# A change to a kernel

A Trainium2 kernel in raw Bass. Each change is traced through the code before it is run; then its result is given, and at the end why.

## The inputs

From the reference program:

~~~python
kernel_name = 'mk_adj_ffn_d1_adj_r2_8a59fe'
~~~

The reference program's inputs, by name, type and shape:

~~~text
x: float32 [8, 2048, 128]
adj: float32 [2048, 2048]
L0_gnn_W: float32 [128, 128]
L0_ffn_router_w: float32 [8, 128]
L0_ffn_w1: float32 [8, 128, 128]
L0_ffn_b1: float32 [8, 128]
L0_ffn_w2: float32 [8, 128, 128]
L0_ffn_b2: float32 [8, 128]
~~~

## The kernel

This version passes the check below. Parts that the changes do not touch are left out, as marked.

~~~python
import concourse.bass as bass
from concourse import mybir
from contextlib import ExitStack
FP32 = mybir.dt.float32
FP32R = mybir.dt.float32r
ALU = mybir.AluOpType
ACT = mybir.ActivationFunctionType
AX = mybir.AxisListType
P = 128
class Plan:
    pass
def wait(eng, semaphore, n):
# ... lines 13 to 16 left out
def gnn_moe_kernel(nc, x, adj, gnn_w, router_w, w1, b1, w2, b2, out):
    B, N, D = x.shape
    E = router_w.shape[0]
    MB = N // P
    CW = 512
    Q = CW // P
    U = 2 * MB
    v = Plan()
    v.x, v.adj, v.gnn_w, v.router_w, v.w1, v.b1, v.w2, v.b2, v.out = x, adj, gnn_w, router_w, w1, b1, w2, b2, out
    v.B, v.N, v.D, v.E, v.MB, v.CW, v.Q, v.U = B, N, D, E, MB, CW, Q, U
# ... lines 27 to 29 left out
    v.z_dram = nc.dram_tensor("z_scratch", (U, P, 2, CW), FP32, kind="Internal").ap()
    v.c_dram = nc.dram_tensor("c_scratch", (U, 3 * E, CW), FP32, kind="Internal").ap()
    v.res_dram = nc.dram_tensor("res_scratch", (U, P, CW), FP32, kind="Internal").ap()
# ... lines 33 to 35 left out
    with ctx:
# ... lines 37 to 47 left out
        def sem(name):
            return ctx.enter_context(nc.semaphore(name))
# ... lines 50 to 58 left out
        v.d_inv = sb("d_inv", [P, MB], FP32)
        v.d_out = sb("d_out", [P, MB], FP32)
# ... lines 61 to 99 left out
        v.x_var = sb("x_var", [P, U, Q], FP32, at)
        v.x_rstd = sb("x_rstd", [P, U, Q], FP32, at)
# ... lines 102 to 115 left out
        T = v.T = 4 * Q
# ... lines 117 to 154 left out
        R = v.R = 4
# ... lines 156 to 188 left out
def project_program(nc, sem, v):
    Q, CW, MB = v.Q, v.CW, v.MB
    ps_x, ps_p = v.banks[4], v.banks[5]
    pr = Plan()
# ... lines 193 to 195 left out
    pr.x_mv_done = x_mv_done = sem("x_mv_done")
# ... lines 197 to 199 left out
    pr.xt_turned = xt_turned = sem("xt_turned")
    pr.xt_copied = xt_copied = sem("xt_copied")
    hw_done = sem("hw_done")
    hw_kept = sem("hw_kept")
    pr.hw_scaled = hw_scaled = sem("hw_scaled")
    y1_made = sem("y1_made")
    y1_hi_done = sem("y1_hi_done")
    pr.y1_lo_done = y1_lo_done = sem("y1_lo_done")
# ... lines 208 to 213 left out
    def load(sp, k):
        h, m = place(k)
        free = k - 3 if k < MB else k - 1
        wait(sp, xt_turned, free)
        wait(sp, x_mv_done, free)
        sp.dma_start(v.x_raw[slot(k)][:, :, :], v.x_units[h, m]).then_inc(x_in[slot(k)], 16)
    def average_w(pe):
        pe.matmul(ps_p[:, 0:P], v.mean_of[:, :], v.gnn_w_sb[:, :], start=True, stop=True).then_inc(w_mean_done, 1)
    def centre_w(dve):
        dve.wait_ge(w_mean_done, 1)
        dve.tensor_tensor(out=v.gnn_w_sb[:, :], in0=v.gnn_w_sb[:, :], in1=ps_p[:, 0:P],
                          op=ALU.subtract).then_inc(w_centred, 1)
    def statistics(dve, k):
        raw = v.x_raw[slot(k)]
        dve.wait_ge(x_in[slot(k)], loads_until(k))
        for q in range(Q):
            dve.bn_stats(out=v.x_stats[:, q, :], in_=raw[:, q, :])
        dve.drain()
        for q in range(Q):
            last = dve.bn_aggr(out=v.x_mv[:, q, :], in_=v.x_stats[:, q, :])
        last.then_inc(x_mv_done, 1)
        dve.wait_ge(x_mv_done, k + 1)
        dve.tensor_scalar(v.x_var[:, k, :], v.x_mv[:, :, 1], v.EPS, None, ALU.add).then_inc(x_var_done, 1)
    def invert(pool, ks):
        a, b = ks[0], ks[-1] + 1
        pool.wait_ge(x_var_done, b)
        pool.tensor_tensor(out=v.x_rstd[:, a:b, :].rearrange("p k q -> p (k q)"),
                           in0=v.x_var[:, a:b, :].rearrange("p k q -> p (k q)"), in1=v.neg_half[:, 0:Q * (b - a)],
                           op=ALU.pow).then_inc(x_rstd_done, b - a)
    def scale_kept(pool, k):
        _, m = place(k)
        pool.wait_ge(x_rstd_done, k + 1)
        pool.wait_ge(hw_kept, k + 1)
        hw = v.hw0[:, m, :].rearrange("p (q f) -> p q f", f=P)
        pool.tensor_tensor(out=hw, in0=hw, in1=v.x_rstd[:, k, :, None].to_broadcast([P, Q, P]),
                           op=ALU.mult).then_inc(hw_scaled, 1)
    def scale_by_d(pool, k):
        _, m = place(k)
        pool.wait_ge(x_rstd_done, k + 1)
        pool.tensor_scalar(v.y_scale[:, m, :], v.x_rstd[:, k, :], v.d_inv[:, m:m + 1], None,
                           ALU.mult).then_inc(y_scale_done, 1)
# ... lines 255 to 280 left out
    def scale(dve, k):
# ... lines 282 to 288 left out
        dve.tensor_tensor(out=v.y1_whole[m][:, :].rearrange("p (q f) -> p q f", f=P),
                          in0=ps_p[:, :].rearrange("p (q f) -> p q f", f=P),
                          in1=v.y_scale[:, m, :, None].to_broadcast([P, Q, P]), op=ALU.mult).then_inc(y1_made, 1)
# ... lines 292 to 300 left out
    pr.load, pr.average_w, pr.centre_w, pr.statistics, pr.invert = load, average_w, centre_w, statistics, invert
    pr.scale_kept, pr.scale_by_d, pr.turn_x, pr.copy_x, pr.project = scale_kept, scale_by_d, turn_x, copy_x, project
    pr.keep, pr.scale, pr.high, pr.low = keep, scale, high, low
    return pr
def stage_program(nc, sem, v):
    MB, Q = v.MB, v.Q
    ps_t = [v.banks[2], v.banks[3]]
    st = Plan()
    diag_done = sem("diag_done")
    st.s_turned = s_turned = sem("s_turned")
    st.hi_made = hi_made = sem("hi_made")
    st.lo_made = lo_made = sem("lo_made")
    st.acc_done = sem("acc_done")
    st.stage_out = [sem(f"stage_out{i}") for i in range(2)]
    def column(u):
        return MB - 1 - u
    def n_groups(u):
        return (column(u) + Q - 1) // Q
    st.groups_before = [sum(n_groups(i) for i in range(u)) for u in range(MB + 1)]
    st.ops_before = [u + st.groups_before[u] for u in range(MB + 1)]
    ops_with = [st.ops_before[u] + 2 + g for u in range(MB) for g in range(n_groups(u))]
# ... lines 322 to 326 left out
    def diagonal(dve, u):
        n = column(u)
        dve.wait_ge(v.deg_step, v.deg_steps_until(n))
        b = block(n, n)
        dve.scalar_tensor_tensor(out=v.s_tri[:, b, :], in0=v.ident[:, :], scalar=v.deg_neg[:, n:n + 1],
                                 in1=v.s_tri[:, b, :], op0=ALU.mult, op1=ALU.add).then_inc(diag_done, 1)
# ... lines 333 to 346 left out
        n, G = column(u), st.groups_before[u] + g
        if G >= 2:
            pe.wait_ge(lo_made, ops_with[G - 2])
        for m in range(Q * g, min(Q * g + Q, n)):
            i = m - Q * g
            last = pe.transpose(ps_t[G % 2][:, i * P:(i + 1) * P], v.s_tri[:, block(n, m), :], v.ident[:, :])
        last.then_inc(s_turned, 1)
    def high_group(act, u, g):
        n, G = column(u), st.groups_before[u] + g
        a, b = Q * g, min(Q * g + Q, n)
        act.wait_ge(s_turned, G + 1)
        act.activation(v.stage[u % 2][:, 0, a:b, :].rearrange("p m f -> p (m f)"), ps_t[G % 2][:, 0:(b - a) * P],
                       ACT.Copy).then_inc(hi_made, 1)
    def low_group(dve, u, g):
        n, G = column(u), st.groups_before[u] + g
        a, b = Q * g, min(Q * g + Q, n)
        dve.wait_ge(hi_made, ops_with[G])
        dve.tensor_tensor(out=v.stage[u % 2][:, 1, a:b, :].rearrange("p m f -> p (m f)"),
                          in0=ps_t[G % 2][:, 0:(b - a) * P],
                          in1=v.stage[u % 2][:, 0, a:b, :].rearrange("p m f -> p (m f)").bitcast(FP32),
                          op=ALU.subtract).then_inc(lo_made, 1)
    st.n_groups, st.diagonal, st.high_direct, st.low_direct = n_groups, diagonal, high_direct, low_direct
    st.turn_group, st.high_group, st.low_group = turn_group, high_group, low_group
    return st
def setup_stage(nc, sem, v):
    E, MB, CW, Q = v.E, v.MB, v.CW, v.Q
    low, up, s_tri, ident = v.low, v.up, v.s_tri, v.ident
    low_in = [sem(f"low_in{i}") for i in range(3)]
    up_in = [sem(f"up_in{i}") for i in range(3)]
    consts_made = sem("consts_made")
    turned = sem("turned")
    summed = v.summed = sem("summed")
    relued = v.relued = sem("relued")
    col_added = sem("col_added")
    col_done = sem("col_done")
# ... lines 382 to 387 stand in the diff
    v.small_loads = 3
# ... lines 389 to 395 stand in the diff
    ps_d = v.banks[7]
    def n_groups(j):
        return j // Q + 1
    first_group = [sum(n_groups(j) for j in ROWS[:r]) for r in range(MB + 1)]
    v.all_groups = first_group[MB]
    def until_row(j):
        return first_group[MB - j]
    def part_of(n):
        return [a <= n < b for a, b in PARTS].index(True)
    v.deg_steps_until = lambda n: STEPS * part_of(n) + 5
    v.deg_steps = STEPS * len(PARTS)
    pr = v.pr = project_program(nc, sem, v)
    st = v.st = stage_program(nc, sem, v)
    def jobs(r):
        return range(job_first[r], job_first[r + 1]) if 0 <= r < MB else range(0)
    def row_part(j, a, b):
        if a < 8:
            return s_tri[:, 16 * a + j:16 * (b - 1) + j + 1:16, :]
        return s_tri[:, 16 * j + a - 120:16 * j + b - 120, :]
    def sync(sp):
# ... lines 416 to 429 stand in the diff
        pool.memset(v.mean_of[:, :], 1.0 / P).then_inc(consts_made, 1)
        pool.memset(v.neg_half[:, :], -0.5).then_inc(consts_made, 1)
        pool.memset(v.col_sum[:, MB - 1, :], 0.0).then_inc(consts_made, 1)
        for e in range(E):
            pool.memset(v.rev_iota[:, :, e:e + 1], float(E - e)).then_inc(consts_made, 1)
        pool.wait_ge(consts_made, 5 + E)
        pool.affine_select(out=ident[:, :], in_=ident[:, :], compare_op=ALU.not_equal, fill=1.0,
                           base=0, pattern=[[-1, P]], channel_multiplier=1).then_inc(consts_made, 1)
        def add_columns(j):
            pool.wait_ge(relued, until_row(j))
            wait(pool, col_added, 14 - j)
            for a, b in ((0, min(j, 8)), (8, j)):
                if b > a:
                    into, row = v.col_sum[:, a:b, :], row_part(j, a, b)
                    if j == MB - 2:
                        last = pool.tensor_copy(into, row)
                    else:
                        last = pool.tensor_tensor(out=into, in0=into, in1=row, op=ALU.add)
            last.then_inc(col_added, 1)
        def root(p):
            a, b = PARTS[p]
            pool.wait_ge(deg_step, STEPS * p + 4)
# ... lines 452 to 468 stand in the diff
            act.dma_start(v.rwt_sb[:, :], v.router_w.rearrange("e d -> d e")).then_inc(small_in, 16)
            act.dma_start(v.b1_sb[:, :], v.b1.rearrange("e h -> h e")).then_inc(small_in, 16)
        def relu(r, j, g):
            n = first_group[r] + g
            act.wait_ge(summed, n + 1)
            row = row_part(j, Q * g, min(Q * g + Q, j + 1))
            act.activation(row, row, ACT.Relu, accum_out=v.deg_low[:, j, g:g + 1]).then_inc(relued, 1)
        def y_high(m):
            act.wait_ge(d_ready, part_of(m) + 1)
            act.wait_ge(pr.hw_scaled, MB - m)
            if m < 8:
                act.wait_ge(summed, first_group[10])
            act.activation(v.y0_hi[:, m, :], v.hw0[:, m, :], ACT.Identity,
# ... lines 482 to 496 stand in the diff
                act.wait_ge(pr.x_mv_done, MB)
                st.high_direct(act, 0)
                for g in range(2):
                    st.high_group(act, 0, g)
# ... lines 501 to 507 stand in the diff
        def turn(r, j, g):
            n = first_group[r] + g
            s = SET[r]
            if g == 0:
                same = [i for i in range(r + 1) if SET[i] == s]
                pe.wait_ge(low_in[s], 16 * len(same))
                if j:
                    pe.wait_ge(up_in[s], 16 * len([i for i in same if ROWS[i]]))
            if n >= 3:
                pe.wait_ge(summed, n - 2)
            for k in range(Q * g, min(Q * g + Q, j + 1)):
                src = up[s][:, k, :] if k < j else low[s][:, j * P:(j + 1) * P]
                i = k - Q * g
                last = pe.transpose(ps_a[n % 3][:, i * P:(i + 1) * P], src, ident[:, :])
            last.then_inc(turned, 1)
        def column_sum(k):
            pe.wait_ge(relued, until_row(MB - 1))
            if part_of(k):
                pe.wait_ge(deg_step, STEPS * (part_of(k) - 1) + 2)
            out = ps_d[:, k:k + 1]
            if k < MB - 1:
                last = pe.matmul(out, s_tri[:, block(MB - 1, k), :], v.one_col[:, :], start=True, stop=(k == MB - 2))
            if k <= MB - 3:
                pe.wait_ge(col_added, 14 - k)
# ... lines 532 to 549 stand in the diff
                    st.turn_group(pe, 0, g)
# ... lines 551 to 556 stand in the diff
        def add(r, j, g):
            n = first_group[r] + g
            s = SET[r]
            dve.wait_ge(turned, n + 1)
            a, b = Q * g, min(Q * g + Q, j + 1)
            dve.tensor_tensor(out=row_part(j, a, b),
                              in0=ps_a[n % 3][:, 0:(b - a) * P].rearrange("p (a f) -> p a f", f=P),
                              in1=low[s][:, a * P:b * P].rearrange("p (a f) -> p a f", f=P),
                              op=ALU.add).then_inc(summed, 1)
        def degrees(p):
            a, b = PARTS[p]
            first = STEPS * p
            dve.wait_ge(relued, until_row(a))
            dve.tensor_reduce(out=v.deg_row[:, a:b], in_=v.deg_low[:, a:b, :], axis=AX.X, op=ALU.add).then_inc(deg_step, 1)
            dve.wait_ge(deg_step, first + 1)
            dve.wait_ge(col_done, MB - a)
            dve.tensor_tensor(out=v.deg_raw[:, a:b], in0=ps_d[:, a:b], in1=v.deg_row[:, a:b], op=ALU.add).then_inc(deg_step, 1)
            dve.wait_ge(deg_step, first + 2)
            dve.tensor_scalar(v.deg_none[:, a:b], v.deg_raw[:, a:b], 0.0, None, ALU.is_le).then_inc(deg_step, 1)
            dve.wait_ge(deg_step, first + 3)
            dve.scalar_tensor_tensor(out=v.deg_safe[:, a:b], in0=v.deg_raw[:, a:b], scalar=0.5, in1=v.deg_none[:, a:b],
# ... lines 578 to 603 stand in the diff
                    st.low_group(dve, 0, g)
# ... lines 605 to 615 stand in the diff
    stage.sync, stage.gpsimd, stage.tensor, stage.scalar, stage.vector = sync, gpsimd, tensor, scalar, vector
    return stage
def graph_stage(nc, sem, v):
    B, E, MB, CW, Q, U, T = v.B, v.E, v.MB, v.CW, v.Q, v.U, v.T
    ident, pr, st = v.ident, v.pr, v.st
    acc = [v.banks[0], v.banks[1]]
    ps_c, ps_z, ps_r = v.banks[4], v.banks[6], v.banks[7]
    acc_done = st.acc_done
    stage_in = [sem(f"stage_in{i}") for i in range(2)]
    evicted = sem("evicted")
    x_res_in = sem("x_res_in")
    x1_done = sem("x1_done")
    mv_done = sem("mv_done")
    var_done = sem("var_done")
    rstd_done = sem("rstd_done")
    z_done = sem("z_done")
    res_done = sem("res_done")
    zt_done = sem("zt_done")
    z_t_done = sem("z_t_done")
    z_hi_done = sem("z_hi_done")
    z_lo_done = sem("z_lo_done")
    logits_done = sem("logits_done")
    logits_copied = sem("logits_copied")
    route_step = sem("route_step")
    shift_done = sem("shift_done")
    exp_done = sem("exp_done")
    gate_done = sem("gate_done")
    gate_turned = sem("gate_turned")
    gate_copied = sem("gate_copied")
    res_out = [sem(f"res_out{h}") for h in range(2)]
    z_out = [sem(f"z_out{h}") for h in range(2)]
    gate_out = [[sem(f"gate_out{h}{i}") for i in range(2)] for h in range(2)]
    v.acc_done = acc_done
    v.half_stores = [[(res_out[h], 16 * MB), (z_out[h], 16 * MB), (gate_out[h][0], 8 * MB), (gate_out[h][1], 8 * MB)]
                     for h in range(2)]
    STEPS_A, STEPS_B = 11, 6
    STEPS = STEPS_A + STEPS_B
    def half(u):
        return u // MB
    def node_block(u):
        return MB - 1 - u if u < MB else u - MB
    def unit(u):
        return MB * half(u) + node_block(u)
# ... lines 659 to 667 stand in the diff
        if u > MB:
            eng.wait_ge(sems[1], 16 * (u - MB))
        elif u > 0:
            eng.wait_ge(sems[0], 16 * u)
    def sync(sp):
        def store_stage(u):
            sp.wait_ge(st.lo_made, st.ops_before[u + 1])
            sp.dma_start(v.s_dram[node_block(u)], v.stage[u % 2][:, :, :, :].bitcast(FP32)).then_inc(st.stage_out[u % 2], 16)
        def load_stage(n):
            s = (n + 1) % 2
            sp.wait_ge(acc_done, MB + n - 1)
            if n == 2:
                for i in range(2):
                    sp.wait_ge(st.stage_out[i], 16 * 7)
            sp.dma_start(v.stage[s][:, :, :, :].bitcast(FP32), v.s_dram[n]).then_inc(stage_in[s], 16)
        def load_x(u):
            wait(sp, x1_done, u)
            sp.dma_start(v.x_res[:, :, :], v.x_units[half(u), node_block(u)]).then_inc(x_res_in, 16)
        def store_unit(u):
            sp.wait_ge(res_done, u + 1)
            sp.dma_start(v.res_dram[unit(u)], v.res[:, :, :].rearrange("p q f -> p (q f)")).then_inc(res_out[half(u)], 16)
            sp.wait_ge(z_hi_done, u + 1)
            sp.wait_ge(z_lo_done, u + 1)
            sp.dma_start(v.z_dram[unit(u)], v.z_hl[:, :, :].bitcast(FP32)).then_inc(z_out[half(u)], 16)
        v.store_unit = store_unit
        sp.wait_ge(v.summed, v.all_groups)
        for u in range(U):
            if MB < u + 1 < U and node_block(u + 1) >= 2:
                load_stage(node_block(u + 1))
            if u < MB - 2:
                store_stage(u)
            load_x(u)
            for k in jobs(u + 1):
                pr.load(sp, k)
            if u == MB + 4:
                sp.wait_ge(acc_done, MB)
# ... lines 704 to 708 left out
    def tensor(pe):
        S_AT = (2, 4, 10, 13)
        def turn_z(u):
# ... lines 712 to 716 left out
        def route(u):
# ... lines 718 to 723 left out
        def turn_gate(u):
# ... lines 725 to 729 left out
        def between(u, i):
            ahead = u + 1 < MB
            ks = jobs(u)
            if ks and i in (1, 5):
                wait(pe, gate_copied, gates_before[u])
                pr.turn_x(pe, ks[i // 4])
            if ks and i in (6, 9):
                pr.project(pe, ks[i // 9])
            if ahead and i in S_AT and S_AT.index(i) < st.n_groups(u + 1):
                st.turn_group(pe, u + 1, S_AT.index(i))
            if i in (8, 11) and gates_in(u):
                if ks:
                    pe.wait_ge(pr.xt_copied, ks[1] + 1)
                turn_gate(gates_in(u)[i // 11])
            if u and i == 12:
                turn_z(u - 1)
            if u and i == 15:
                route(u - 1)
        pe.wait_ge(v.relued, v.all_groups)
        for u in range(U):
            h = half(u)
            if h == 0:
                s = u % 2
                pe.wait_ge(st.lo_made, st.ops_before[u + 1])
                order = range(MB - 1, -1, -1)
            else:
                s = (u + 1) % 2
                if node_block(u) >= 2:
                    pe.wait_ge(stage_in[s], 16 * (node_block(u) // 2))
                order = range(MB)
            wait(pe, evicted, u - 1)
            out = acc[u % 2]
            for i, m in enumerate(order):
                if u == 0:
                    pe.wait_ge(v.y_lo_done, MB - m)
                if u == MB:
                    pe.wait_ge(pr.y1_lo_done, m + 1)
                y_hi, y_lo = (v.y0_hi[:, m, :], v.y0_lo[:, m, :]) if h == 0 else (v.y1[m][:, 0, :], v.y1[m][:, 1, :])
                s_hi, s_lo = v.stage[s][:, 0, m, :], v.stage[s][:, 1, m, :]
                pe.matmul(out[:, :], s_hi, y_hi, start=(i == 0), stop=False)
                pe.matmul(out[:, :], s_hi, y_lo, start=False, stop=False)
                last = pe.matmul(out[:, :], s_lo, y_hi, start=False, stop=(i == MB - 1))
# ... lines 772 to 778 stand in the diff
            act.wait_ge(acc_done, u + 1)
            wait(act, res_done, u)
            n = node_block(u)
            act.activation(v.x1[:, :, :].rearrange("p q f -> p (q f)"), acc[u % 2][:, :], ACT.Relu,
                           scale=v.d_out[:, n:n + 1]).then_inc(evicted, 1)
        def copy_z(u):
            act.wait_ge(zt_done, u + 1)
            wait(act, logits_done, u)
            wait(act, z_lo_done, u)
            act.activation(v.z_t[:, :], ps_z[:, :], ACT.Copy).then_inc(z_t_done, 1)
            landed(act, z_out, u)
            act.wait_ge(z_t_done, u + 1)
            act.activation(v.z_hl[:, 0, :], v.z_t[:, :], ACT.Copy).then_inc(z_hi_done, 1)
        def exps(batch):
            act.wait_ge(shift_done, batch + 1)
            act.activation(v.expo[:, :, :], v.shifted[:, :, :], ACT.Exp).then_inc(exp_done, 1)
        def copy_gate(u):
            i = u % 2
            act.wait_ge(gate_turned, u + 1)
            if u >= MB + 2:
                act.wait_ge(gate_out[1][i], 16 * ((u - MB) // 2))
            elif u >= 2:
                act.wait_ge(gate_out[0][i], 16 * (u // 2))
            act.activation(v.gate_t[i][:, :], ps_c[0:3 * E, :], ACT.Copy).then_inc(gate_copied, 1)
            act.wait_ge(gate_copied, u + 1)
            act.dma_start(v.c_dram[unit(u)], v.gate_t[i][:, :]).then_inc(gate_out[half(u)][i], 16)
        def store_last(u):
            act.wait_ge(res_done, u + 1)
            act.dma_start(v.res_dram[unit(u)], v.res[:, :, :].rearrange("p q f -> p (q f)")).then_inc(res_out[1], 16)
# ... lines 808 to 821 stand in the diff
                if ks and g < 2:
                    pr.copy_x(act, ks[g])
                if ks and g >= 2:
                    pr.high(act, ks[g - 2])
                if g == 2:
                    for w in gates_in(u)[0:1]:
                        copy_gate(w)
                if ahead and g < st.n_groups(u + 1):
                    st.high_group(act, u + 1, g)
            for w in gates_in(u)[1:2]:
# ... lines 832 to 841 stand in the diff
            pool.wait_ge(var_done, u + 1)
            pool.tensor_tensor(out=v.rstd[:, :], in0=v.var_eps[:, :], in1=v.neg_half[:, 0:Q],
                               op=ALU.pow).then_inc(rstd_done, 1)
            pool.wait_ge(rstd_done, u + 1)
            wait(pool, zt_done, u)
            for q in range(Q):
                last = pool.tensor_scalar(v.z[:, q, :], v.x1[:, q, :], v.mv[:, q, 0:1], v.rstd[:, q:q + 1],
                                          ALU.subtract, ALU.mult)
            last.then_inc(z_done, 1)
            pool.wait_ge(z_done, u + 1)
            landed(pool, res_out, u)
            pool.tensor_tensor(out=v.res[:, :, :], in0=v.x1[:, :, :], in1=v.z[:, :, :], op=ALU.add).then_inc(res_done, 1)
        for u in range(U):
            if u:
                finish_unit(u - 1)
            if jobs(u + 1):
                pr.invert(pool, jobs(u + 1))
                for k in jobs(u + 1):
                    pr.scale_by_d(pool, k)
            if u == MB + 5:
                v.weights_low(pool)
        finish_unit(U - 1)
    def vector(dve):
        def mid(u):
            dve.wait_ge(evicted, u + 1)
            dve.wait_ge(x_res_in, 16 * (u + 1))
            dve.tensor_tensor(out=v.x1[:, :, :], in0=v.x1[:, :, :], in1=v.x_res[:, :, :], op=ALU.add).then_inc(x1_done, 1)
            dve.wait_ge(x1_done, u + 1)
            for q in range(Q):
                dve.bn_stats(out=v.stats[:, q, :], in_=v.x1[:, q, :])
            dve.drain()
            wait(dve, z_done, u)
            for q in range(Q):
                last = dve.bn_aggr(out=v.mv[:, q, :], in_=v.stats[:, q, :])
            last.then_inc(mv_done, 1)
# ... lines 877 to 888 left out
        def pick(batch):
            first = STEPS * batch
            dve.wait_ge(logits_copied, 4 * batch + 4)
            for n, (values, chosen) in enumerate(((v.logits, v.is_1st), (v.others, v.is_2nd))):
                k = first + 6 * n
                dve.tensor_reduce(out=v.top[:, :], in_=values[:, :, :], axis=AX.X, op=ALU.max).then_inc(route_step, 1)
                dve.wait_ge(route_step, k + 1)
                if n == 0:
                    wait(dve, exp_done, batch)
                    dve.tensor_tensor(out=v.shifted[:, :, :], in0=values[:, :, :], in1=spread(v.top),
                                      op=ALU.subtract).then_inc(shift_done, 1)
                dve.tensor_tensor(out=v.same[:, :, :], in0=values[:, :, :], in1=spread(v.top),
                                  op=ALU.is_equal).then_inc(route_step, 1)
                dve.wait_ge(route_step, k + 2)
                dve.tensor_tensor(out=v.key[:, :, :], in0=v.same[:, :, :], in1=v.rev_iota[:, :, :],
                                  op=ALU.mult).then_inc(route_step, 1)
                dve.wait_ge(route_step, k + 3)
                dve.tensor_reduce(out=v.top_key[:, :], in_=v.key[:, :, :], axis=AX.X, op=ALU.max).then_inc(route_step, 1)
                dve.wait_ge(route_step, k + 4)
                dve.tensor_tensor(out=chosen[:, :, :], in0=v.key[:, :, :], in1=spread(v.top_key),
                                  op=ALU.is_equal).then_inc(route_step, 1)
                dve.wait_ge(route_step, k + 5)
                if n == 0:
                    dve.scalar_tensor_tensor(out=v.others[:, :, :], in0=chosen[:, :, :], scalar=-3.0e38, in1=values[:, :, :],
                                             op0=ALU.mult, op1=ALU.add).then_inc(route_step, 1)
                    dve.wait_ge(route_step, k + 6)
        def weigh(batch):
            first = STEPS * batch + STEPS_A
            dve.tensor_tensor(out=v.same[:, :, :], in0=v.is_1st[:, :, :], in1=v.is_2nd[:, :, :],
                              op=ALU.add).then_inc(route_step, 1)
            dve.wait_ge(exp_done, batch + 1)
            dve.tensor_reduce(out=v.sum_all[:, :], in_=v.expo[:, :, :], axis=AX.X, op=ALU.add)
            dve.wait_ge(route_step, first + 1)
            dve.tensor_tensor(out=v.picked[:, :, :], in0=v.expo[:, :, :], in1=v.same[:, :, :],
                              op=ALU.mult).then_inc(route_step, 1)
            dve.wait_ge(route_step, first + 2)
            dve.tensor_reduce(out=v.sum_top[:, :], in_=v.picked[:, :, :], axis=AX.X, op=ALU.add).then_inc(route_step, 1)
            dve.wait_ge(route_step, first + 3)
            dve.scalar_tensor_tensor(out=v.guarded[:, :], in0=v.sum_all[:, :], scalar=1e-12, in1=v.sum_top[:, :],
                                     op0=ALU.mult, op1=ALU.max).then_inc(route_step, 1)
            dve.wait_ge(route_step, first + 4)
            dve.reciprocal(v.inv_top[:, :], v.guarded[:, :]).then_inc(route_step, 1)
            dve.wait_ge(route_step, first + 5)
            gate, high, low = (v.gate_parts[:, :, i * E:(i + 1) * E] for i in range(3))
            wait(dve, gate_turned, 4 * batch)
            dve.tensor_tensor(out=gate, in0=v.picked[:, :, :], in1=spread(v.inv_top), op=ALU.mult).then_inc(route_step, 1)
            dve.wait_ge(route_step, first + 6)
            dve.tensor_copy(high.bitcast(FP32R), gate)
            dve.drain()
            dve.tensor_tensor(out=low.bitcast(FP32R), in0=gate, in1=high, op=ALU.subtract).then_inc(gate_done, 1)
        for u in range(U):
            ahead = u + 1 < MB
            ks = jobs(u)
# ... lines 942 to 948 stand in the diff
                    st.low_group(dve, u + 1, g)
                if ks and g < 2:
# ... lines 951 to 965 stand in the diff
    stage.sync, stage.gpsimd, stage.tensor, stage.scalar, stage.vector = sync, gpsimd, tensor, scalar, vector
    return stage
def graph_tail(parts, t):
    for part, u in parts.get(t, []):
        part(u)
def expert_stage(nc, sem, v):
    E, MB, CW, Q, U, R = v.E, v.MB, v.CW, v.Q, v.U, v.R
    ps_h = [v.banks[2], v.banks[3]]
    ps_o = [v.banks[0], v.banks[1]]
    ps_t = v.banks[5]
    LAG = 3
    weights_in = [sem(f"weights_in{i}") for i in range(2)]
    b2_in = sem("b2_in")
    b2_placed = sem("b2_placed")
    w_hi_made = sem("w_hi_made")
    w_lo_made = sem("w_lo_made")
    z_in = [sem(f"z_in{i}") for i in range(2)]
    c_in = [sem(f"c_in{i}") for i in range(2)]
    c_all_in = [sem(f"c_all_in{i}") for i in range(4)]
    r_in = [sem(f"r_in{i}") for i in range(2)]
    h_done = sem("h_done")
    gelu_done = sem("gelu_done")
    gated_done = sem("gated_done")
    hi_done = sem("hi_done")
    lo_done = sem("lo_done")
    o_done = sem("o_done")
    ot_copied = sem("ot_copied")
    o_turned = sem("o_turned")
    fin_done = sem("fin_done")
    stored = [sem(f"stored{i}") for i in range(2)]
    def load_weights(sp):
        sp.dma_start(v.w_raw[:, 0, :, :], v.w1.rearrange("e d h -> d e h")).then_inc(weights_in[0], 16)
        sp.dma_start(v.w_raw[:, 1, :, :], v.w2.rearrange("e h d -> h e d")).then_inc(weights_in[1], 16)
        for i in range(2):
            sp.dma_start(v.b2_raw[i * E:(i + 1) * E, :], v.b2).then_inc(b2_in, 16)
    def weights_high(act):
# ... lines 1002 to 1018 left out
    def over_units(eng, body):
        for s in range(2):
            body(0, s, s)
        with eng.Fori(1, U // 2) as h:
            for s in range(2):
                body(h, s, 2 * h + s)
    def sync(sp):
        def body(h, s, u):
# ... lines 1027 to 1029 left out
            if known and u == 1:
                sp.wait_ge(v.acc_done, U - 1)
            unit_gates = v.c_dram[bass.ds(u, 1)]
            for half in range(2):
                first = half * E // 2
                wait(sp, gated_done, E * (u - 2) + first + E // 2 if not known else 0)
                sp.dma_start(v.c_all[s][:, first:first + E // 2, :],
                             unit_gates[:, first:first + E // 2, :].rearrange(
# ... lines 1038 to 1061 left out
    def gpsimd(pool):
# ... lines 1063 to 1069 left out
        for s in range(2):
            pool.wait_ge(stored[s], 16 * (U // 2))
    def tensor(pe):
# ... lines 1073 to 1101 left out
        def body(h, s, u):
            known = isinstance(u, int)
            for e in range(E):
# ... lines 1105 to 1111 left out
                if known:
                    graph_tail(v.tail_tensor, E * u + e)
        over_units(pe, body)
        for e in range(E - LAG, E):
            down_product(1, U - 1, e)
        turn_out(U - 1)
    def scalar(act):
# ... lines 1119 to 1133 left out
        def body(h, s, u):
            known = isinstance(u, int)
            for e in range(E):
# ... lines 1137 to 1143 left out
                if known:
                    graph_tail(v.tail_scalar, E * u + e)
        over_units(act, body)
        high(U - 1, E - 1)
        copy_out(U - 1, 1)
    def vector(dve):
        def scale(u, s, e):
# ... lines 1151 to 1155 left out
            dve.tensor_tensor(out=v.gated[e % R][:, :], in0=v.c_all[s][:, e, :], in1=v.act_h[e % R][:, :],
                              op=ALU.mult).then_inc(gated_done, 1)
# ... lines 1158 to 1179 left out
        low(U - 1, E - 1)
        finish(U - 1, 1)
# ... lines 1182 to 1199 left out
~~~

## The check

Each version is built for the chip and then run in the instruction-level simulator with its race detector on. The run must end, and the outputs must be finite and agree with the reference within bounds. A version can fail by a data race, a semaphore race, a deadlock, NaN or inf, wrong values, a read of memory that it has not written, or a refusal by the build. The simulator fills memory that was never written with NaN and refuses most reads of bytes that still belong to an earlier tile. The race detector takes semaphore waits and drains, with what follows from them, as order. Queue order serves between TensorE's matmuls and transposes, except in the row-tile case below; on another engine it does not order a compute instruction's write after an earlier compute instruction's read, whatever the distance. It also counts as data races, when nothing orders them, two engines on one PSUM bank and 32-partition quadrant, reads included; two matmuls from different row tiles of one tiling mode into one bank and quadrant; and two Pool instructions in which different Q7 cores both read or both write the same 16 partitions, the cores being counted from each operand's start partition. A wait on an engine's compute instruction covers its earlier compute instructions. Most reads of SBUF or PSUM bytes last written under another tensor's name are refused, padding included.

## Change 1, to the kernel above

~~~diff
--- before.py
+++ after.py
@@ -382,6 +382,7 @@
     zeroed = sem("zeroed")
     deg_step = v.deg_step = sem("deg_step")
     d_ready = v.d_ready = sem("d_ready")
+    d_out_made = v.d_out_made = sem("d_out_made")
     y_hi_done = sem("y_hi_done")
     y_lo_done = v.y_lo_done = sem("y_lo_done")
     small_in = v.small_in = sem("small_in")
@@ -389,7 +390,7 @@
     ROWS = list(range(MB - 1, -1, -1))
     SET = [r % 3 if r < 12 else 1 + r % 2 for r in range(MB)]
     PARTS = [(8, 16), (3, 8), (0, 3)]
-    STEPS = 6
+    STEPS = 5
     JOBS = [2, 2, 2, 2, 1, 1, 1, 1, 1, 1, 1, 1, 0, 0, 0, 0]
     job_first = [sum(JOBS[:r]) for r in range(MB + 1)]
     ps_a = [v.banks[0], v.banks[1], v.banks[6]]
@@ -416,14 +417,14 @@
         for r, j in enumerate(ROWS):
             s = SET[r]
             before = [i for i in range(r) if SET[i] == s]
+            for k in jobs(r):
+                pr.load(sp, k)
             if before:
                 sp.wait_ge(summed, first_group[before[-1] + 1])
             sp.dma_start(low[s][:, 0:(j + 1) * P], v.adj[j * P:(j + 1) * P, 0:(j + 1) * P]).then_inc(low_in[s], 16)
             if j:
                 sp.dma_start(up[s][:, 0:j, :],
                              v.adj[0:j * P, j * P:(j + 1) * P].rearrange("(i p) n -> p i n", p=P)).then_inc(up_in[s], 16)
-            for k in jobs(r):
-                pr.load(sp, k)
     def gpsimd(pool):
         pool.memset(ident[:, :], 0.0).then_inc(consts_made, 1)
         pool.memset(v.one_col[:, :], 1.0).then_inc(consts_made, 1)
@@ -452,17 +453,21 @@
             pool.tensor_tensor(out=v.d_inv[:, a:b], in0=v.deg_safe[:, a:b], in1=v.neg_half[:, a:b],
                                op=ALU.pow).then_inc(d_ready, 1)
         for r, j in enumerate(ROWS):
-            if jobs(r):
-                pr.invert(pool, jobs(r))
             if 1 <= j <= MB - 2:
                 add_columns(j)
-            for k in jobs(r - 3):
-                pr.scale_kept(pool, k)
+            if r in (2, 4, 8, 12):
+                first = 4 * (2, 4, 8, 12).index(r)
+                pr.invert(pool, range(first, first + 4))
             if r == 9:
                 root(0)
+            if r in (10, 11, 12, 13):
+                for k in range(2 * (r - 10), 2 * (r - 10) + 2):
+                    pr.scale_kept(pool, k)
             if r == 14:
                 root(1)
         root(2)
+        for k in range(8, MB):
+            pr.scale_kept(pool, k)
     def scalar(act):
         act.dma_start(v.gnn_w_sb[:, :], v.gnn_w).then_inc(small_in, 16)
         with nc.allow_non_contiguous_dma(reason="small transposed constants"):
@@ -482,15 +487,12 @@
                            scale=v.d_inv[:, m:m + 1]).then_inc(y_hi_done, 1)
         act.wait_ge(zeroed, 1)
         for r, j in enumerate(ROWS):
-            for g in range(n_groups(j)):
-                relu(r, j, g)
-            for k in jobs(r - 1):
+            for k in jobs(r):
                 pr.copy_x(act, k)
                 if k:
                     pr.keep(act, k - 1)
-            if r in (10, 11):
-                for m in range(15 - 4 * (r - 10), 11 - 4 * (r - 10), -1):
-                    y_high(m)
+            for g in range(n_groups(j)):
+                relu(r, j, g)
             if r == 12:
                 pr.keep(act, MB - 1)
                 act.wait_ge(pr.xt_turned, MB)
@@ -501,7 +503,7 @@
             if r == 13:
                 for g in range(2, 4):
                     st.high_group(act, 0, g)
-        for m in range(7, -1, -1):
+        for m in range(MB - 1, -1, -1):
             y_high(m)
     def tensor(pe):
         pe.wait_ge(consts_made, 6 + E)
@@ -532,18 +534,17 @@
             if k != MB - 2:
                 last = pe.matmul(out, v.col_sum[:, k, :], v.one_col[:, :], start=(k == MB - 1), stop=True)
             last.then_inc(col_done, 1)
+        pe.wait_ge(small_in, 16 * v.small_loads)
+        pr.average_w(pe)
         for r, j in enumerate(ROWS):
-            for g in range(n_groups(j)):
-                turn(r, j, g)
-            if r == 1:
-                pe.wait_ge(small_in, 16 * v.small_loads)
-                pr.average_w(pe)
-            for k in jobs(r - 1):
+            for k in jobs(r):
                 pr.turn_x(pe, k)
                 if k:
                     pr.project(pe, k - 1)
-            if j + 1 < MB:
-                column_sum(j + 1)
+            for g in range(n_groups(j)):
+                turn(r, j, g)
+            if j + 2 < MB:
+                column_sum(j + 2)
             if r == 12:
                 pr.project(pe, MB - 1)
                 for g in range(2):
@@ -551,6 +552,7 @@
             if r == 13:
                 for g in range(2, 4):
                     st.turn_group(pe, 0, g)
+        column_sum(1)
         column_sum(0)
     def vector(dve):
         dve.memset(v.deg_low[:, :, :], 0.0).then_inc(zeroed, 1)
@@ -578,26 +580,23 @@
                                      op0=ALU.mult, op1=ALU.add).then_inc(deg_step, 1)
             dve.wait_ge(deg_step, first + 4)
             dve.tensor_scalar(v.deg_neg[:, a:b], v.deg_safe[:, a:b], -2.0, None, ALU.mult).then_inc(deg_step, 1)
-            dve.wait_ge(d_ready, p + 1)
-            dve.tensor_scalar(v.d_out[:, a:b], v.d_inv[:, a:b], -0.5, None, ALU.mult).then_inc(deg_step, 1)
+        def outward():
+            dve.wait_ge(d_ready, len(PARTS))
+            dve.tensor_scalar(v.d_out[:, :], v.d_inv[:, :], -0.5, None, ALU.mult).then_inc(d_out_made, 1)
         def y_low(m):
             dve.wait_ge(y_hi_done, MB - m)
             dve.scalar_tensor_tensor(out=v.y0_lo[:, m, :], in0=v.hw0[:, m, :], scalar=v.d_inv[:, m:m + 1],
                                      in1=v.y0_hi[:, m, :].bitcast(FP32), op0=ALU.mult,
                                      op1=ALU.subtract).then_inc(y_lo_done, 1)
+        pr.centre_w(dve)
         for r, j in enumerate(ROWS):
+            for k in jobs(r):
+                pr.statistics(dve, k)
             for g in range(n_groups(j)):
                 add(r, j, g)
-            if r == 1:
-                pr.centre_w(dve)
-            for k in jobs(r):
-                pr.statistics(dve, k)
-            if r == 9:
+            if r == 10:
                 degrees(0)
                 st.diagonal(dve, 0)
-            if r in (10, 11):
-                for m in range(15 - 4 * (r - 10), 11 - 4 * (r - 10), -1):
-                    y_low(m)
             if r == 12:
                 st.low_direct(dve, 0)
                 for g in range(2):
@@ -605,11 +604,12 @@
             if r == 13:
                 for g in range(2, 4):
                     st.low_group(dve, 0, g)
-            if r == 14:
+            if r == 15:
                 degrees(1)
-        for m in range(7, 2, -1):
+        degrees(2)
+        for m in range(MB - 1, 2, -1):
             y_low(m)
-        degrees(2)
+        outward()
         for m in range(2, -1, -1):
             y_low(m)
     stage = Plan()
@@ -659,9 +659,9 @@
     def jobs(u):
         return [MB + 2 * (u - 8), MB + 2 * (u - 8) + 1] if 8 <= u < MB else []
     def gates_in(u):
-        if u < 6 or (u - 6) % 4 > 1:
+        if u < 7 or (u - 7) % 4 > 1:
             return []
-        first = 4 * ((u - 6) // 4) + 2 * ((u - 6) % 4)
+        first = 4 * ((u - 7) // 4) + 2 * ((u - 7) % 4)
         return [first, first + 1]
     gates_before = [sum(len(gates_in(i)) for i in range(u)) for u in range(U + 1)]
     def landed(eng, sems, u):
@@ -772,7 +772,7 @@
                 if i == MB - 1:
                     last.then_inc(acc_done, 1)
                 between(u, i + 1)
-        v.tail_tensor = {5: [(turn_z, U - 1)], 7: [(route, U - 1)], 12: [(turn_gate, U - 4)], 13: [(turn_gate, U - 3)],
+        v.tail_tensor = {1: [(turn_gate, U - 6)], 2: [(turn_gate, U - 5)], 5: [(turn_z, U - 1)], 7: [(route, U - 1)], 12: [(turn_gate, U - 4)], 13: [(turn_gate, U - 3)],
                          14: [(turn_gate, U - 2)], 15: [(turn_gate, U - 1)]}
     def scalar(act):
         def evict(u):
@@ -808,14 +808,12 @@
             act.wait_ge(z_hi_done, u + 1)
             act.wait_ge(z_lo_done, u + 1)
             act.dma_start(v.z_dram[unit(u)], v.z_hl[:, :, :].bitcast(FP32)).then_inc(z_out[1], 16)
-        act.wait_ge(v.deg_step, v.deg_steps)
+        act.wait_ge(v.d_out_made, 1)
         for u in range(U):
             ahead = u + 1 < MB
             ks = jobs(u)
             if u:
                 evict(u - 1)
-            if u >= 5 and (u - 5) % 4 == 0:
-                exps((u - 5) // 4)
             if ahead:
                 st.high_direct(act, u + 1)
             for g in range(4):
@@ -832,10 +830,12 @@
                 copy_gate(w)
             if u:
                 copy_z(u - 1)
+            if u >= 5 and u % 4 == 1:
+                exps((u - 5) // 4)
             if u == MB + 5:
                 v.weights_high(act)
         evict(U - 1)
-        v.tail_scalar = {6: [(copy_z, U - 1)], 8: [(store_last, U - 1)], 9: [(exps, 7)], 13: [(copy_gate, U - 4)],
+        v.tail_scalar = {2: [(copy_gate, U - 6)], 3: [(copy_gate, U - 5)], 6: [(copy_z, U - 1)], 8: [(store_last, U - 1)], 9: [(exps, 7)], 13: [(copy_gate, U - 4)],
                          14: [(copy_gate, U - 3)], 15: [(copy_gate, U - 2), (copy_gate, U - 1)]}
     def gpsimd(pool):
         def finish_unit(u):
@@ -942,7 +942,8 @@
             if u:
                 mid(u - 1)
             if ahead:
-                st.diagonal(dve, u + 1)
+                if u == 0:
+                    st.diagonal(dve, 1)
                 st.low_direct(dve, u + 1)
             for g in range(4):
                 if ahead and g < st.n_groups(u + 1):
@@ -951,15 +952,17 @@
                     pr.scale(dve, ks[g])
                 if ks and g >= 2:
                     pr.low(dve, ks[g - 2])
+                if g == 1 and u >= 5 and u % 4 == 1:
+                    pick((u - 5) // 4)
+                if g == 1 and u >= 6 and u % 4 == 2:
+                    weigh((u - 6) // 4)
             for k in jobs(u + 1):
                 pr.statistics(dve, k)
+            if u + 2 < MB:
+                st.diagonal(dve, u + 2)
             if u:
                 z_low(u - 1)
                 copy_logits(u - 1)
-            if u >= 4 and u % 4 == 0:
-                pick(u // 4 - 1)
-            if u >= 5 and u % 4 == 1:
-                weigh((u - 5) // 4)
         mid(U - 1)
         v.tail_vector = {6: [(z_low, U - 1)], 8: [(copy_logits, U - 1), (pick, 7)], 10: [(weigh, 7)]}
     stage = Plan()
~~~

### Trace

1. The diff in order.
- New semaphore `d_out_made`; `STEPS` goes from 6 to 5.
- Setup sync issues the x loads before the adjacency loads.
- Setup Pool inverts four units at r = 2, 4, 8, 12, runs `scale_kept` 0..7 at r = 10..13 and 8..15 after `root(2)`.
- Setup Act does `copy_x`/`keep` at row r before the relus; every `y_high` goes to the end.
- Setup PE runs `average_w` first, turns x before the row, and uses `column_sum(j + 2)`.
- Setup DVE has `centre_w` first, statistics before adds, degrees at r = 10, 15 and the end, and `outward`.
- Graph: `gates_in` is one unit later, gates 26 and 27 go to the tails, Act waits `d_out_made`, and `exps`, `pick`, `weigh`, `diagonal` move.

2. Does `STEPS = 5` match the increments? `degrees` raises reduce 1, raw 2, none 3, safe 4, neg 5, and the sixth (d_out) is gone. `root(p)` waits `STEPS * p + 4`, which is safe. `deg_steps_until` adds 5, which is neg. `column_sum` waits `STEPS * (part - 1) + 2`, which is raw. The counts agree.

3. Who orders `v.d_out`? `outward` waits `d_ready` 3, so all of `d_inv` is written, and writes all 16 columns. Act waits `d_out_made` 1 before any `evict`. Pool's `scale_by_d` also reads `d_inv`, with no direct wait on `d_ready`. It first runs at u = 7, behind `finish_unit(6)`, whose `var_done` wait leads back through DVE `mid` and Act `evicted` to `d_out_made` and so to `d_ready`. Ordered.

4. Bank 7 during degrees. The Trainium skill's PSUM page says two engines on one bank and quadrant collide, reads included. PE issues `column_sum(15)` at j = 13, `column_sum(8)` at j = 6 (r = 9), `column_sum(7)` at r = 10. DVE's `degrees(0)` at r = 10 waits `col_done` 8, exactly columns 15..8, and column 7 waits `deg_step` 2, after the read. `degrees(1)` at r = 15 waits 13, reached by `column_sum(3)` at r = 14; column 2 waits 7 = 5 + 2. `degrees(2)` waits 16. No overlap.

5. Can that block? `column_sum(8)` needs `col_added` 6, meaning Pool rows j = 14..9, r = 1..6. Pool stops in `root(0)` at r = 9 for `deg_step` 4; `column_sum(7)` needs `col_added` 7, given at r = 7. DVE adds row 5, then runs `degrees(0)`, while PE has already turned row 5 before `column_sum(7)`. At r = 14 Pool finishes `add_columns(1)`, then waits for `deg_step` 9 in `root(1)`. `column_sum(3)` needs `col_added` 11, given at r = 11. PE turns row 0 before `column_sum(2)` and DVE adds row 0 before `degrees(1)`. Columns 1 and 0 need 13 and 14, both raised before `root(1)`. No cycle.

6. The x pipeline at first. PE has `turn_x(0)`, `turn_x(1)`, `project(0)`; Act has `copy_x(0)`, `copy_x(1)`, `keep(0)`; the orders match. Sync at r = 3 loads k = 6, 7 and waits `xt_turned` and `x_mv_done` at 3 and 4, which come at r = 1 before that row's adds. At the end, r = 11 has `turn_x(15)`, `project(14)`, `copy_x(15)`, `keep(14)`, and r = 12 has `project(15)` and `keep(15)`. The bodies of the turn, copy and project helpers are left out; their sequence is unchanged. `centre_w` waits `w_mean_done`, raised after PE's `small_in` wait, and all three small DMAs are issued before Act blocks.

7. Pool inversion. At r = 2 units 0..3 need `x_var_done` 4, given by DVE at r = 1; 8 at r = 3; 12 at r = 7; 16 at r = 11. The widest operand is `neg_half[:, 0:16]`, and `root(0)` already uses up to column 16. `scale_kept(k)` waits `x_rstd_done` k + 1 and `hw_kept` k + 1, covering both reads.

8. Does the tail of setup cycle? `y_high(7)` needs `hw_scaled` 9, so `root(2)`, so `deg_step` 14, and DVE runs `degrees(2)` before any `y_low`. `y_low(3)` waits `y_hi_done` 13, and Act gets there without `outward`. Then `outward` needs only `d_ready` 3. This closes.

9. Is the early `diagonal` safe? Indices run 0 in setup, 1 at u = 0, then u + 2 up to 15: each once and in order. It writes only `block(n, n)`, while `turn_group` reads blocks `(n, m)` with m < n. Its `deg_step` wait is long met. The direct helpers are left out, but their order relative to their own diagonal is retained.

10. Routing counts. `pick` runs at u = 5, 9..29 (batches 0..6) and needs `logits_copied` 4; `copy_logits(3)` ended u = 4, and `copy_logits(4)` comes after `pick(0)`. Does that copy race with the reads of `logits`? The last read is the `others` instruction, waited with `route_step, k + 6`, so it is ordered. `exps` runs at the end of u = 5, 9..29, `weigh` at u = 6, 10..30. `exps(b + 1)` overwrites `expo` after `shift_done`, raised in `pick(b + 1)` behind `weigh(b)`. `pick` waits `exp_done` before rewriting `shifted`. `weigh(1)` at u = 10 wants `gate_turned` 4, and gates 2, 3 turned at u = 8.

11. Gates run [0,1] at u = 7, [2,3] at 8, then [22,23] at 28 and [24,25] at 31; tails take 26..31. None is missing or doubled. `weigh(6)` at u = 30 wants 24, which is met; `weigh(7)` at tail 10 wants 28, met by PE tail slots 1 and 2.

12. Bank 4 is shared by x turns and gates. At u = 8, `turn_x` waits `gate_copied` 2, gates at i = 8 wait `xt_copied` ks[1] + 1, and Act runs both `copy_x` at g < 2 before `copy_gate(2)` at g = 2. At u = 15 the same holds for [8,9]. In the tail, PE gate 27 at slot 2 follows Act's copy of 26 at slot 2, which needs only products PE issued earlier. Experts use banks 0..3 and 5, so bank 4 is free.

13. Do moved writes meet aliased bytes? `y_high` and `y_low` only move later, past all sums. `high_direct` still follows `xt_turned` and `x_mv_done` at 16. `copy_x` and `keep` go one row earlier, and the addresses of their buffers are left out; nothing printed ties them to the adjacency sets.

14. No fault was found on the printed lines. The riskiest new access is PE's bank 7 write after DVE's degree read, closed by `STEPS * (part_of(k) - 1) + 2`. The remaining doubt is in the omitted helpers and addresses. The forecast is a pass.

Verdict before the run: it passes the check (chance of passing: 83 in 100).

### Result

The version passed the check. It also gave the right result on a Trainium2 chip.

## Why change 1 passed

A near version deadlocked:

~~~text
DeadlockException: Deadlock detected!
simulate(): machine quiescent with 17 timeline(s) still parked — deadlock:
  Core 0: PE waits for DVE, DVE waits for PE.
  The program has branches, so an instruction said to be still to come may never run.
  Core 0: PE is stuck at I-1765 (Matmult, kernel.py:531): deg_step (Sem113) is 0 and must be >= 2. DVE I-6261 (TensorReduce, kernel.py:571) would add 1, but comes 2 instructions after I-6257, where DVE is stuck; 14 more instructions would add to it.
[cut]
~~~

From that version to this one:

~~~diff
--- before.py
+++ after.py
@@ -544,6 +544,6 @@
             for g in range(n_groups(j)):
                 turn(r, j, g)
-            if j + 1 < MB:
-                column_sum(j + 1)
+            if j + 2 < MB:
+                column_sum(j + 2)
             if r == 12:
                 pr.project(pe, MB - 1)
@@ -553,4 +553,5 @@
                 for g in range(2, 4):
                     st.turn_group(pe, 0, g)
+        column_sum(1)
         column_sum(0)
     def vector(dve):
@@ -604,5 +605,5 @@
                 for g in range(2, 4):
                     st.low_group(dve, 0, g)
-            if r == 14:
+            if r == 15:
                 degrees(1)
         degrees(2)
~~~

The easiest place to break was the loop between PE's column sums and DVE's degrees. `degrees(0)` now runs at r = 10, after `add(10, 5, g)`, which needs PE's turns of row 5. `column_sum(7)` is the first column of the next part and waits for `deg_step` 2, which only `degrees(0)` raises.

With `column_sum(j + 2)`, column 7 falls at j = 5 (r = 10), after that row's `turn` calls. DVE can finish row 5, and column 8, issued at r = 9, supplies `col_done` 8. `degrees(1)` at r = 15 likewise needs `col_done` 13, met by column 3 at r = 14. Column 2 comes after row 0's turns, and `column_sum(1)` follows the loop.

The near version used `column_sum(j + 1)`, which put column 7 at r = 9. PE parked there at I-1765 with `deg_step` 0 and 2 required, before turning row 5. DVE was stuck at I-6257, likely the wait on `turned` in row 5's add, ahead of the reduce I-6261 in `degrees(0)`.

The cycle rule comes from the code and the message. The `deg_step` wait also keeps PE off bank 7 while DVE reads it. The PSUM page names that collision, but no run shown removed the wait.

The trace in hindsight. The forecast was right. Steps 4 and 5 decided it. They put column 8 at r = 9 and column 7 at r = 10, with `col_done` 8 and `deg_step` 2. They also noted that PE "has already turned row 5 before `column_sum(7)`", the order the near version lacked. Recounted, the second part needs 13 columns, reached at r = 14, and column 2 waits for 5 + 2 = 7. Steps 6, 9 and 13 rested partly on left-out helper bodies or buffer addresses; the pass settles those doubts for the simulator, and the separate chip run gave the right result. Step 14 named the bank 7 write as the riskiest access, while the near version's failure was the cycle that step 5 closed.

To carry over. When a reduction that releases another engine's wait moves to a later loop trip, check that the waiting engine first issues everything the reducing engine needs to reach it. Here those were row 5's turns before `column_sum(7)`.
